# A change to a kernel

A Trainium2 kernel in raw Bass. Each change is traced through the code before it is run; then its result is given, and at the end why.

## The inputs

From the reference program:

~~~python
kernel_name = 'mk_adaln_d2_jaxref_r8_4f40ed'
~~~

The reference program's inputs, by name, type and shape:

~~~text
L0_attn_x: float32 [16, 512, 128]
L0_attn_w_attn: float32 [128, 384]
L0_attn_w_proj: float32 [128, 128]
L0_ffn_W_r: float32 [128, 128]
L0_ffn_W_k: float32 [128, 128]
L0_ffn_W_v: float32 [128, 128]
L0_ffn_mu_r: float32 [128]
L0_ffn_mu_k: float32 [128]
L0_c: float32 [16, 128]
L0_wmod: float32 [128, 768]
L1_attn_Wq: float32 [128, 128]
L1_attn_Wk: float32 [128, 128]
L1_attn_Wv: float32 [128, 128]
L1_attn_Wg: float32 [128, 128]
L1_attn_Wo: float32 [128, 128]
L1_attn_gn_w: float32 [128]
L1_attn_gn_b: float32 [128]
L1_ffn_Wqkv: float32 [384, 128]
L1_ffn_bqkv: float32 [384]
L1_ffn_Wo: float32 [128, 128]
L1_ffn_bo: float32 [128]
L1_ffn_g1: float32 [128]
L1_ffn_be1: float32 [128]
L1_ffn_g2: float32 [128]
L1_ffn_be2: float32 [128]
L1_ffn_Wg: float32 [8, 128]
L1_ffn_W1: float32 [8, 128, 512]
L1_ffn_b1: float32 [8, 512]
L1_ffn_W2: float32 [8, 512, 128]
L1_ffn_b2: float32 [8, 128]
L1_c: float32 [16, 128]
L1_wmod: float32 [128, 768]
~~~

## The kernel

This version passes the check below. Parts that the changes do not touch are left out, as marked.

~~~python
from contextlib import ExitStack
import concourse.bass as bass
from concourse import mybir
F32 = mybir.dt.float32
I32 = mybir.dt.int32
U32 = mybir.dt.uint32
ALU = mybir.AluOpType
ACT = mybir.ActivationFunctionType
AX = mybir.AxisListType
B, T, C = 16, 512, 128
P = 128
TPB = T // P
NT = B * TPB
H, D = 16, 8
# ... lines 15 to 26 left out
def wait(e, sem, value):
    if isinstance(value, int) and value <= 0:
        return
    e.wait_ge(sem, value)
def prologue(nc, A, K):
    with ExitStack() as ctx:
        sb = lambda n, s, d=F32: ctx.enter_context(nc.sbuf_tensor(n, s, d))
        sem = lambda n: ctx.enter_context(nc.semaphore(n))
# ... lines 35 to 60 left out
        def diagonals(e, g, done):
            if g >= 2:
                e.wait_ge(wg_ps, g - 1)
            e.tensor_tensor(diag[:, g % 2, :, :], K.ident[:, :].unsqueeze(1).to_broadcast([P, 4, P]),
                            gates[:, g // 4, 4 * (g % 4):4 * (g % 4) + 4].unsqueeze(2).to_broadcast([P, 4, P]),
                            ALU.mult).then_inc(done, 1)
        with nc.Block() as block:
            @block.sync
            def _(sp):
# ... lines 70 to 74 left out
                for g in range(4):
                    sp.dma_start(K.X[:, 16 * g:16 * g + 16, :],
# ... lines 77 to 85 left out
                sp.dma_start(K.blk[:, :, :], A["k_blk"].rearrange("p (h j) -> p h j", h=H)).then_inc(s_tab, 16)
# ... lines 87 to 90 left out
                sp.dma_start(bo_row[:, :], row(A["L1_ffn_bo"]).to_broadcast([P, P])).then_inc(s_v, 16)
# ... lines 92 to 153 left out
            def _(v):
# ... lines 155 to 159 left out
                def clamp(out, x, tmp):
                    link(v.scalar_tensor_tensor(out=tmp[0], in0=x, scalar=-1.0, in1=x, op0=ALU.mult, op1=ALU.max))
                    link(v.tensor_scalar(tmp[1], x, 0.0, 2.0, ALU.is_ge, ALU.mult))
                    link(v.tensor_scalar(tmp[0], tmp[0], GATE_MIN, None, ALU.max))
                    link(v.scalar_tensor_tensor(out=out, in0=tmp[1], scalar=-1.0, in1=tmp[0],
                                                op0=ALU.add, op1=ALU.mult))
                def x_stats(n):
                    if n % 16 == 0:
                        v.wait_ge(K.x_in[n // 16], 16)
                    tile_stats(v, K, K.X, n, stats)
# ... lines 170 to 172 left out
                v.tensor_copy(sc_rep[:, :, :], sc[:, 16:32].unsqueeze(1).to_broadcast([P, 8, 16])).then_inc(crep, 1)
# ... lines 174 to 177 left out
                for k in (CA0, CB0, CA1):
                    link(v.tensor_scalar(K.mod[:, k, :], K.mod[:, k, :], 1.0, None, ALU.add))
# ... lines 180 to 185 left out
                v.tensor_copy(bv_rep[:, :], K.cols[:, BV:BV + 1].to_broadcast([P, P])).then_inc(vrep, 1)
                v.wait_ge(tab_ps, 1)
                link(v.tensor_copy(K.tab[:, 0, :], ps[0][:, 0:P]))
                link(v.tensor_scalar(K.tab[:, 1, :], ps[0][:, P:2 * P], 1.0, None, ALU.add))
# ... lines 190 to 192 left out
                link(v.tensor_tensor(K.bo[:, :], ps[5][:, P:2 * P], bo_row[:, :], ALU.add))
def finish_stats_vector(v, K, var_ready, std_ready, rstd_ready, part=0, n=slice(0, NT)):
    mean0, m20, mean1, m21 = (K.bn[:, n, i] for i in (1, 2, 4, 5))
    v.tensor_tensor(K.diff[:, n], mean0, mean1, ALU.subtract).then_inc(var_ready, 1)
    v.tensor_tensor(K.var[:, n], m20, m21, ALU.add).then_inc(var_ready, 1)
    v.wait_ge(var_ready, 5 * part + 2)
    v.scalar_tensor_tensor(out=K.std[:, n], in0=K.diff[:, n], scalar=P / 4.0, in1=K.diff[:, n],
                           op0=ALU.mult, op1=ALU.mult).then_inc(var_ready, 1)
    v.wait_ge(var_ready, 5 * part + 3)
    v.tensor_tensor(K.var[:, n], K.var[:, n], K.std[:, n], ALU.add).then_inc(var_ready, 1)
    v.tensor_tensor(K.diff[:, n], mean0, mean1, ALU.add).then_inc(var_ready, 1)
    v.wait_ge(std_ready, part + 1)
    v.reciprocal(K.rstd[:, n], K.std[:, n]).then_inc(rstd_ready, 1)
    v.wait_ge(rstd_ready, 2 * part + 1)
    v.wait_ge(var_ready, 5 * part + 5)
    v.scalar_tensor_tensor(out=K.nmr[:, n], in0=K.diff[:, n], scalar=-0.5, in1=K.rstd[:, n],
                           op0=ALU.mult, op1=ALU.mult).then_inc(rstd_ready, 1)
def finish_stats_scalar(act, K, var_ready, std_ready, rstd_ready, part=0, n=slice(0, NT)):
    act.wait_ge(var_ready, 5 * part + 4)
    act.activation(K.std[:, n], K.var[:, n], ACT.Sqrt, bias=K.eps[:, 0:1], scale=1.0 / P).then_inc(std_ready, 1)
    act.wait_ge(rstd_ready, 2 * part + 2)
def tile_stats(v, K, x, n, done):
    v.bn_stats(K.bn[:, ds(n, 1), :].rearrange("p a f -> p (a f)"), x[:, ds(n, 1), :].rearrange("p a f -> p (a f)"))\
     .then_inc(done, 1)
def attention(nc, A, K, layer):
# ... lines 218 to 225 stand in the diff
        sem = lambda n: ctx.enter_context(nc.semaphore(f"a{layer}_{n}"))
        pb = lambda n: ctx.enter_context(nc.psum_tensor(f"a{layer}_{n}", [P, 512], F32))
        pS = [pb(f"pS{c}") for c in range(3)]
        pR, pT, pQ, pI, pO = pb("pR"), pb("pT"), pb("pQ"), pb("pI"), pb("pO")
        xn = sb("xn", [P, TPB, P])
# ... lines 231 to 242 stand in the diff
            ea = sb("ea", [P, 2, 2 * P])
            eb = sb("eb", [P, 2, 2 * P])
            den = sb("den", [P, H])
            wqkv = K.wqkv0[:, :]
        else:
            ra = sb("ra", [P, 2, 2 * P])
            rb = sb("rb", [P, 2, 2 * P])
            gate = sb("gate", [P, 2 * T])
            sq = sb("sq", [P, P])
            vs = sb("vs", [P, H])
            sd = sb("sd", [P, H])
# ... lines 254 to 260 stand in the diff
        gate_ps, gate_ready, rope_read, rope_b = sem("gate_ps"), sem("gate_ready"), sem("rope_read"), sem("rope_b")
        kv_ready, u_done, t_done, red_done = sem("kv_ready"), sem("u_done"), sem("t_done"), sem("red_done")
        p_done, r_ready, q_T, qT_ready = sem("p_done"), sem("r_ready"), sem("q_T"), sem("qT_ready")
        inter_ps, inter_ready = sem("inter_ps"), sem("inter_ready")
        den_done, rec_done, y_ready, y_T, yT_ready = (sem("den_done"), sem("rec_done"), sem("y_ready"),
                                                      sem("y_T"), sem("yT_ready"))
        aff_done, sq_done, var_done, sd_done = sem("aff_done"), sem("sq_done"), sem("var_done"), sem("sd_done")
        proj_ps, x_done, bn_done, x_out = sem("proj_ps"), sem("x_done"), sem("bn_done"), sem("x_out")
        gw_ready, gw_out = sem("gw_ready"), sem("gw_out")
        YT = P + H * J
        yT_read = yT_ready if layer == 0 else aff_done
        qk_free = qk_ready if layer == 0 else rope_read
        def tile(t, n):
            return t[:, ds(n, 1), :].rearrange("p a f -> p (a f)")
        def column(t, n):
            return t[:, ds(n, 1)]
        def near(b, t, d):
            if isinstance(b, int) and not 0 <= 4 * b + t + d < NT:
                return None
            return b + (t + d) // 4, (t + d) % 4
        def act_normalise(act, b, t):
            wait(act, xn_T, 4 * b - 3 + t)
            act.activation(xn[:, t, :], tile(K.X, 4 * b + t), ACT.Identity, bias=column(K.nmr, 4 * b + t),
                           scale=column(K.rstd, 4 * b + t)).then_inc(xn_ready, 1)
        def pe_transpose_x(pe, b):
            for t in range(TPB):
                pe.wait_ge(xn_ready, 4 * b + t + 1)
                if t == 0:
                    wait(pe, hT_ready if layer == 0 else gate_ready, b)
                pe.transpose(pT[:, t * P:(t + 1) * P], xn[:, t, :], K.ident[:, :]).then_inc(xn_T, 1)
        def act_modulate(act, b):
            act.wait_ge(xn_T, 4 * b + 4)
            wait(act, qkv_ps, 4 * b)
            if layer == 1:
# ... lines 295 to 297 left out
        def bank_of(b, t, start):
            return (pQ, pO, pI, pR)[t] if start else pQ
# ... lines 300 to 306 left out
        def act_qkv(act, b, t, start=False):
# ... lines 308 to 310 left out
            wait(act, kv_ready, m - 3)
            if t < 3:
                wait(act, p_done, 3 * b - 3 + t + 1)
            act.activation(vv[:, t, :, 0:D], pQ[:, 2 * P:3 * P].rearrange("p (h j) -> p h j", h=H),
                           ACT.Copy).then_inc(v_ready, 1)
            if layer == 0:
# ... lines 317 to 321 left out
        def slot_free(e, b, t):
            m = 4 * b + t
            wait(e, kv_ready, m - 3)
            wait(e, t_done, 3 * (m - 3))
# ... lines 326 to 329 left out
        def vec_qk(v, b, t, start=False):
            m = 4 * b + t
            pQ = bank_of(b, t, start)
            if layer == 0:
# ... lines 334 to 336 left out
                v.scalar_tensor_tensor(out=qk[:, t, :], in0=pQ[:, 0:2 * P], scalar=1.0, in1=eb[:, t % 2, :],
                                       op0=ALU.add, op1=ALU.max).then_inc(qk_ready, 1)
            else:
                v.wait_ge(v_ready, m + 1)
                wait(v, qk_ready, m - 1)
                v.tensor_tensor(ra[:, t % 2, :], pQ[:, 0:2 * P], K.rope_c[:, t, :], ALU.mult).then_inc(rope_b, 1)
                pv = pQ[:, 0:2 * P].rearrange("p (g u i) -> p g u i", u=2, i=D // 2)
                rv = rb[:, t % 2, :].rearrange("p (g u i) -> p g u i", u=2, i=D // 2)
                sv = K.rope_s[:, t, :].rearrange("p (g u i) -> p g u i", u=2, i=D // 2)
                v.tensor_tensor(rv[:, :, 0, :], pv[:, :, 1, :], sv[:, :, 0, :], ALU.mult).then_inc(rope_b, 1)
                v.tensor_tensor(rv[:, :, 1, :], pv[:, :, 0, :], sv[:, :, 1, :], ALU.mult).then_inc(rope_read, 1)
        def pool_rope(pool, b, t):
            m = 4 * b + t
            pool.wait_ge(rope_read, m + 1)
            pool.wait_ge(rope_b, 2 * m + 2)
            slot_free(pool, b, t)
            pool.tensor_tensor(qk[:, t, :], ra[:, t % 2, :], rb[:, t % 2, :], ALU.add).then_inc(qk_ready, 1)
        def pool_kv(pool, n, t):
            pool.wait_ge(qk_ready, n + 1)
# ... lines 356 to 367 stand in the diff
                          start=True, stop=True).then_inc(u_done, 1)
        def pe_inter(pe, b, t):
            pe.wait_ge(qT_ready, 3 * b + t)
            pe.wait_ge(r_ready, 3 * b + t)
            wait(pe, yT_read, 4 * b + t - 2)
            pe.matmul(pI[:, P:P + H * J], qT[:, :], R[:, :, :].rearrange("p h j -> p (h j)"),
                      start=True, stop=True).then_inc(inter_ps, 1)
        def pe_state_sum(pe, b, t):
            wait(pe, r_ready, 3 * b + t)
            pe.wait_ge(v_ready, 4 * b + t + 1)
            pe.matmul(pR[:, 0:H * J], qk[:, t, P:2 * P], vv[:, t, :, :].rearrange("p h j -> p (h j)"),
                      start=(t == 0), stop=True, skip_group_check=True).then_inc(p_done, 1)
        def pe_transpose_q(pe, b, t):
            pe.wait_ge(qk_ready, 4 * b + t + 1)
            wait(pe, inter_ready, 3 * b + t - 1)
            pe.transpose(pI[:, 0:P], qk[:, t, 0:P], K.ident[:, :]).then_inc(q_T, 1)
        def pe_transpose_y(pe, b, t):
            m = 4 * b + t
            pe.wait_ge(y_ready, m + 1)
            if t != 2 and near(b, t, 2):
                pe.wait_ge(inter_ready, 3 * b + (2, 3, None, 4)[t])
            else:
                wait(pe, yT_read, m)
            pe.transpose(pI[:, YT:YT + P], y[:, :], K.ident[:, :]).then_inc(y_T, 1)
        def pe_project(pe, b, t):
# ... lines 393 to 405 stand in the diff
            wait(act, inter_ps, 3 * b + t - 1)
            act.activation(qT[:, :], pI[:, 0:P], ACT.Copy).then_inc(qT_ready, 1)
        def act_yT(act, b, t):
            m = 4 * b + t
            act.wait_ge(y_T, m + 1)
            if layer == 0:
                wait(act, proj_ps, m)
                act.activation(yT[:, :], pI[:, YT:YT + P], ACT.Copy).then_inc(yT_ready, 1)
            else:
                wait(act, yT_ready, m)
                act.activation(yaff[:, :], pI[:, YT:YT + P], ACT.Identity, bias=K.cols[:, GN_B:GN_B + 1],
                               scale=K.cols[:, GN_W:GN_W + 1]).then_inc(aff_done, 1)
        def pool_gate(pool, b, t, half):
            m = 4 * b + t
            pool.wait_ge(aff_done, m + 1)
            pool.wait_ge(gate_ready, b + 1)
            wait(pool, proj_ps, m)
            pool.tensor_tensor(yT[:, :], yaff[:, :], gate[:, half * T + t * P:half * T + (t + 1) * P],
                               ALU.mult).then_inc(yT_ready, 1)
        def vec_products(v, b, t):
            n = 4 * b + t
            q = qk[:, t, 0:P].rearrange("p (h i) -> p h i", h=H)
# ... lines 428 to 461 stand in the diff
            v.tensor_scalar(den[:, :], nd[:, t % 2, :, D], EPS_DEN, None, ALU.add).then_inc(den_done, 1)
        def act_square(act, b, t):
            n = 4 * b + t
            act.wait_ge(red_done, n + 1)
            wait(act, var_done, n)
            act.activation(sq[:, :], nd[:, t % 2, :, :].rearrange("p h j -> p (h j)"), ACT.Square)\
               .then_inc(sq_done, 1)
        def act_sd(act, b, t):
            n = 4 * b + t
            act.wait_ge(var_done, n + 1)
            wait(act, rec_done, n)
            act.activation(sd[:, :], vs[:, :], ACT.Sqrt, bias=K.eps[:, 0:1], scale=1.0 / D).then_inc(sd_done, 1)
        def vec_var(v, n):
            v.wait_ge(sq_done, n + 1)
            wait(v, sd_done, n)
            v.tensor_reduce(vs[:, :], sq[:, :].rearrange("p (h j) -> p h j", h=H), AX.X, ALU.add)\
             .then_inc(var_done, 1)
        def vec_rec(v, n):
# ... lines 480 to 494 stand in the diff
            wait(v, x_done, m)
            x = tile(K.X, m)
            v.tensor_tensor(x, pO[:, 0:P], x, ALU.add).then_inc(x_done, 1)
        def act_gate(act, b, half):
            act.wait_ge(gate_ps, b + 1)
            wait(act, yT_ready, 4 * (b - 1))
            act.activation(gate[:, half * T:(half + 1) * T], pT[:, :], ACT.Silu).then_inc(gate_ready, 1)
        def pe_gate(pe, b):
            pe.wait_ge(hT_ready, b + 1)
            pe.matmul(pT[:, :], K.W[:, W_G1, :], hT[:, :], start=True, stop=True).then_inc(gate_ps, 1)
        def pe_batch(pe, b, last=False):
            for t in range(TPB):
                pe_states(pe, b, t)
# ... lines 508 to 515 left out
                if not last:
                    if layer == 1 and t == 1:
# ... lines 518 to 522 left out
                if t == 3 and not last and not (isinstance(b, int) and b == B - 2):
                    pe_transpose_x(pe, b + 2)
        def act_batch(act, b, half, last=False, more=True):
            for t in range(TPB):
# ... lines 527 to 534 left out
                if layer == 1 and near(b, t, -1):
# ... lines 536 to 540 left out
                if layer == 5 and t == 3 and more:
                    act_modulate(act, b + 2)
                if layer == 1:
# ... lines 544 to 547 left out
        def vec_batch(v, b, last=False):
            for t in range(TPB):
                before, out, done = near(b, t, -1), near(b, t, -3), near(b, t, -4)
                vec_products(v, b, t)
                if before:
                    vec_sum(v, *before)
                if layer == 0:
                    if t < 3:
                        vec_state(v, b, t)
                    if before:
                        vec_den(v, 4 * before[0] + before[1], before[1])
                if not last:
                    vec_qk(v, b + 1, t)
# ... lines 561 to 575 stand in the diff
        def pool_batch(pool, b, half, last=False):
            for t in range(TPB):
                if not (last and t == 3):
                    pool_kv(pool, 4 * b + t + 1, (t + 1) % 4)
                if layer == 1:
                    if near(b, t, -3):
# ... lines 582 to 588 stand in the diff
                pe_transpose_x(pe, 0)
                for t in range(TPB):
                    pe_qkv(pe, 0, t, start=True)
                if layer == 1:
                    pe_gate(pe, 0)
                pe_transpose_x(pe, 1)
                pe.wait_ge(v_ready, 4)
                pe.wait_ge(qk_free, 4)
                pe_batch(pe, 0)
                with pe.Fori(1, B - 2) as b:
                    pe_batch(pe, b)
                pe_batch(pe, B - 2)
                pe_batch(pe, B - 1, last=True)
# ... lines 602 to 607 left out
            def _(act):
# ... lines 609 to 617 left out
                if layer == 1:
# ... lines 619 to 626 left out
                if layer == 1:
                    act_square(act, B - 1, 3)
                act_yT(act, B - 1, 2)
                if layer == 1:
                    act_sd(act, B - 1, 3)
                act_yT(act, B - 1, 3)
            @block.vector
            def _(v):
                v.memset(vv[:, :, :, :], 1.0).then_inc(ones_set, 1)
                finish_stats_vector(v, K, var_ready, std_ready, rstd_ready)
                for t in range(TPB):
                    vec_qk(v, 0, t, start=True)
                vec_batch(v, 0)
                with v.Fori(1, B - 1) as b:
                    vec_batch(v, b)
                vec_batch(v, B - 1, last=True)
                vec_sum(v, B - 1, 3)
                if layer == 0:
# ... lines 645 to 653 stand in the diff
                    for n in range(NT - 4, NT):
                        tile_stats(v, K, K.X, n, bn_done)
            @block.gpsimd
            def _(pool):
                if layer == 1:
                    pool.tensor_tensor(K.gw[:, :], K.rows[:, 2, :], K.tab[:, 2, :], ALU.mult).then_inc(gw_ready, 1)
                    for t in range(3):
                        pool_rope(pool, 0, t)
                pool_kv(pool, 0, 0)
                pool_batch(pool, 0, 0)
                with pool.Fori(0, B // 2 - 1) as i:
                    pool_batch(pool, 2 * i + 1, 1)
                    pool_batch(pool, 2 * i + 2, 0)
                pool_batch(pool, B - 1, 1, last=True)
                if layer == 1:
# ... lines 669 to 671 left out
            def _(sp):
                if layer == 0:
                    row = lambda v: v.rearrange("(a n) -> a n", a=1)
                    sp.dma_start(K.rope_c[:, :, :], A["k_rope_c"].rearrange("(t p) n -> p t n", p=P)).then_inc(tab_in, 16)
                    sp.dma_start(K.rope_s[:, :, :], A["k_rope_s"].rearrange("(t p) n -> p t n", p=P)).then_inc(tab_in, 16)
                    sp.dma_start(K.smask[:, :], A["k_smask"]).then_inc(tab_in, 16)
                    for i, v in enumerate(("g1", "be1", "g2", "be2")):
                        sp.dma_start(K.rows[:, i, :], row(A["L1_ffn_" + v]).to_broadcast([P, P])).then_inc(tab_in, 16)
                    sp.dma_start(K.w1[:, :, 0:DF], A["L1_ffn_W1"].rearrange("e d f -> d e f")).then_inc(tab_in, 16)
                    sp.dma_start(K.w2[:, :, :, :], A["L1_ffn_W2"].rearrange("e (c p) f -> p e c f", p=P)).then_inc(tab_in, 16)
                    sp.wait_ge(tab_in, 9 * 16)
                if layer == 1:
                    sp.wait_ge(gw_ready, 1)
                    rows = A["ys"][1:1 + B * T, :].rearrange("(g n p) f -> g p n f", p=P, n=4)
                    for g in range(NT // 4):
                        sp.dma_start(rows[g][:, :, 2 * P:], K.gw[:, :].unsqueeze(1).to_broadcast([P, 4, P])).then_inc(gw_out, 16)
                    with sp.Fori(0, B) as b:
                        sp.wait_ge(x_done, 4 * b + 4)
                        sp.dma_start(A["xs"].rearrange("(t p b) f -> b p t f", p=P, t=TPB)[ds(b, 1), :, :, :]
                                     .rearrange("o p t f -> (o p) t f"), K.X[:, ds(4 * b, 4), :]).then_inc(x_out, 16)
                    sp.wait_ge(x_out, 16 * B)
                    sp.wait_ge(gw_out, 16 * (NT // 4))
def token_shift_ffn(nc, A, K):
    with ExitStack() as ctx:
        sb = lambda n, s, d=F32: ctx.enter_context(nc.sbuf_tensor(f"f_{n}", s, d))
        sem = lambda n: ctx.enter_context(nc.semaphore(f"f_{n}"))
        pb = lambda n: [ctx.enter_context(nc.psum_tensor(f"f_{n}{i}", [P, 512], F32)) for i in range(2)]
        pT, pK, pR, pV = pb("pT"), pb("pK"), pb("pR"), pb("pV")
# ... lines 700 to 708 left out
        def act_normalise(act, b):
            for t in range(TPB):
                wait(act, xn_T, 4 * b - 3 + t)
                act.activation(xn[:, t, :], K.X[:, ds(4 * b + t, 1), :].rearrange("p a f -> p (a f)"), ACT.Identity,
# ... lines 713 to 728 left out
        def vec_mix(v, b, p):
            v.wait_ge(d_ready, b + 1)
            wait(v, k_ps, b - 1)
            v.scalar_tensor_tensor(out=xk[:, p, :], in0=d[:, p, :], scalar=K.cols[:, MU_K:MU_K + 1],
                                   in1=h[:, p, 0:T], op0=ALU.mult, op1=ALU.add).then_inc(xk_ready, 1)
            wait(v, r_ps, b - 1)
            v.scalar_tensor_tensor(out=xr[:, p, :], in0=d[:, p, :], scalar=K.cols[:, MU_R:MU_R + 1],
                                   in1=h[:, p, 0:T], op0=ALU.mult, op1=ALU.add).then_inc(xr_ready, 1)
        def pe_kr(pe, b, p):
# ... lines 738 to 742 left out
            for t in range(TPB):
                mm = pe.matmul(pR[p][:, t * P:(t + 1) * P], xr[:, p, t * P:(t + 1) * P], K.W[:, W_RT, :],
# ... lines 745 to 754 left out
        def act_sigmoid(act, b, p):
            act.wait_ge(r_ps, b + 1)
            wait(act, vm_ready, b - 1)
            act.activation(sg[:, p, :], pR[p][:, :], ACT.Sigmoid).then_inc(sg_ready, 1)
# ... lines 759 to 765 left out
        def vec_gate(v, b, p):
# ... lines 767 to 769 left out
            v.tensor_tensor(vm[:, p, :], pV[p][:, :], sg[:, p, :], ALU.mult).then_inc(vm_ready, 1)
        def vec_stats(v, b):
            for t in range(TPB):
                tile_stats(v, K, K.X, 4 * b + t, bn_done)
        def vec_residual(v, b, p):
            v.wait_ge(vm_ready, b + 1)
            x = K.X[:, ds(4 * b, 4), :].rearrange("p a f -> p (a f)")
            v.tensor_tensor(x, vm[:, p, :], x, ALU.add).then_inc(x_done, 1)
        def there(b):
            return not isinstance(b, int) or 0 <= b < B
# ... lines 780 to 795 left out
        def vec_step(v, s, p):
# ... lines 797 to 802 left out
            if there(s - 1):
                vec_residual(v, s - 1, 1 - p)
# ... lines 805 to 843 left out
def attend_batches(nc, A, K):
    G = NT // 4
    with ExitStack() as ctx:
        sb = lambda n, s, d=F32: ctx.enter_context(nc.sbuf_tensor(f"m_{n}", s, d))
        sem = lambda n: ctx.enter_context(nc.semaphore(f"m_{n}"))
        pb = lambda n: ctx.enter_context(nc.psum_tensor(f"m_{n}", [P, 512], F32))
        pT, pq, pk, pv, pS, pO, pU = pb("pT"), pb("pq"), pb("pk"), pb("pv"), pb("pS"), pb("pO"), pb("pU")
        xn, h1, h = (sb(n, [P, 4, P]) for n in ("xn", "h1", "h"))
# ... lines 852 to 870 left out
        flat = lambda t: t[:, :, :].rearrange("p a b -> p (a b)")
        over = lambda row: row.unsqueeze(1).to_broadcast([P, 4, P])
        PARTS = [(-3, 0, 1), (-2, 1, 2), (-1, 2, 4), (0, 4, 6), (2, 6, 10), (5, 10, 16)]
        x_groups = {-3: [0], -2: [1], -1: [2, 3], 0: [4, 5], 1: [6, 7], 2: [8, 9], 3: [10, 11], 4: [12, 13], 5: [14, 15]}
        def act_xn(act, g):
            wait(act, h1_ready, g)
            for t in range(4):
                act.activation(xn[:, t, :], K.X[:, ds(4 * g + t, 1), :].rearrange("p a f -> p (a f)"), ACT.Identity,
                               bias=K.nmr[:, ds(4 * g + t, 1)], scale=K.rstd[:, ds(4 * g + t, 1)]).then_inc(xn_ready, 1)
        def pool_h(pool, g):
            pool.wait_ge(xn_ready, 4 * g + 4)
            wait(pool, h_ready, g)
            pool.tensor_tensor(h1[:, :, :], xn[:, :, :], over(K.tab[:, 1, :]), ALU.mult).then_inc(h1_ready, 1)
# ... lines 884 to 886 left out
            pool.tensor_tensor(h[:, :, :], h1[:, :, :], over(K.tab[:, 0, :]), ALU.add).then_inc(h_ready, 1)
        def pool_h3(pool, g):
            pool.wait_ge(h_ready, g + 1)
            pool.tensor_tensor(K.U[:, ds(4 * g, 4), :], h[:, :, :], over(K.bo[:, :]), ALU.add).then_inc(h3_ready, 1)
        def pool_xb(pool, g):
            pool.wait_ge(xn_ready, 4 * g + 4)
            x = K.X[:, ds(4 * g, 4), :]
            pool.tensor_tensor(x, x, over(gb[:, :]), ALU.add).then_inc(xb_ready, 1)
        def pool_shift(pool, g):
            pool.wait_ge(mx_ready, g + 1)
            wait(pool, ex_ready, g)
            pool.tensor_tensor(s2[:, :, :], sm[:, :, :], mx[:, :].unsqueeze(2).to_broadcast([P, 16, 32]),
# ... lines 899 to 930 left out
        def sp_kx(sp, g):
            sp.wait_ge(kc_ready, g + 1)
            wait(sp, s_ps, g - 1)
            for hd in range(FH):
                rows = slice(32 * hd, 32 * hd + 32)
                sp.dma_start(kx[rows, g % 2, hd, :], kc[rows, g % 2, :]).then_inc(kx_in[g % 2], 16)
        def act_v(act, g):
            act.wait_ge(v_ps, g + 1)
            wait(act, o_ps, g - 3)
            act.activation(flat(v_[:, g % 4, :, :]), pv[:, :], ACT.Copy).then_inc(v_ready, 1)
        def pe_scores(pe, g):
# ... lines 942 to 944 left out
            for t in range(4):
                for c in range(4):
                    at = t * P + 32 * c
                    mm = pe.matmul(pS[32 * c:32 * c + 32, t * P:(t + 1) * P].rearrange("p (h s) -> p h s", h=FH),
# ... lines 949 to 951 left out
        def vec_scores(v, g):
            v.wait_ge(s_ps, g + 1)
            wait(v, s2_ready, g)
            v.scalar_tensor_tensor(out=sm[:, :, :], in0=pS[:, :].rearrange("p (a s) -> p a s", s=32),
                                   scalar=float(FD) ** -0.5, in1=K.smask[:, :].unsqueeze(1).to_broadcast([P, 16, 32]),
                                   op0=ALU.mult, op1=ALU.add).then_inc(sm_ready, 1)
        def vec_max(v, g):
            v.wait_ge(sm_ready, g + 1)
            v.tensor_reduce(mx[:, :], sm[:, :, :], AX.X, ALU.max).then_inc(mx_ready, 1)
        def act_exp(act, g):
            act.wait_ge(s2_ready, g + 1)
            wait(act, pn_ready, g)
            act.activation(flat(ex), flat(s2), ACT.Exp).then_inc(ex_ready, 1)
        def vec_total(v, g):
            v.wait_ge(ex_ready, g + 1)
            wait(v, rc_ready, g)
            v.tensor_reduce(sm_sum[:, :], ex[:, :, :], AX.X, ALU.add).then_inc(sum_ready, 1)
        def vec_reciprocal(v, g):
            v.wait_ge(sum_ready, g + 1)
            wait(v, pn_ready, g)
            v.reciprocal(rc[:, :], sm_sum[:, :]).then_inc(rc_ready, 1)
        def vec_probs(v, g):
            v.wait_ge(rc_ready, g + 1)
            wait(v, pc_ready, g)
            v.tensor_tensor(pn[:, :, :], ex[:, :, :], rc[:, :].unsqueeze(2).to_broadcast([P, 16, 32]),
                            ALU.mult).then_inc(pn_ready, 1)
# ... lines 978 to 982 left out
        def sp_ax(sp, g):
            sp.wait_ge(pc_ready, g + 1)
            wait(sp, o_ps, g - 1)
            for c in range(4):
                rows = slice(32 * c, 32 * c + 32)
                sp.dma_start(ax[rows, g % 2, c, :], pc[rows, g % 2, :, :].rearrange("p a s -> p (a s)"))\
                  .then_inc(ax_in[g % 2], 16)
        def pe_values(pe, g):
# ... lines 991 to 993 left out
            for t in range(4):
                for hd in range(FH):
                    at = t * P + 32 * hd
                    mm = pe.matmul(pO[32 * hd:32 * hd + 32, t * P:(t + 1) * P].rearrange("p (c s) -> p c s", c=4),
# ... lines 998 to 1000 left out
        def act_o(act, g):
            act.wait_ge(o_ps, g + 1)
            wait(act, w_ps, g)
            act.activation(oT[:, :], pO[:, :], ACT.Copy).then_inc(oT_ready, 1)
# ... lines 1005 to 1011 left out
        def vec_u(v, g):
# ... lines 1013 to 1016 left out
            v.tensor_tensor(u, pU[:, :], u, ALU.add).then_inc(u_ready, 1)
# ... lines 1018 to 1072 left out
        def run(e, step, before={}):
            for s in range(-3, G + 3):
                if s in before:
                    before[s]()
                step(e, s)
        with nc.Block() as block:
            @block.sync
            def _(sp):
                xs = A["xs"].rearrange("(g n p) f -> g p n f", p=P, n=4)
                for g in range(G):
                    sp.dma_start(K.X[:, 4 * g:4 * g + 4, :], xs[g]).then_inc(x_in[g], 16)
                rows = A["ys"][1:1 + B * T, :].rearrange("(g n p) f -> g p n f", p=P, n=4)
                def sp_rows(sp, g):
                    sp.wait_ge(xb_ready, g + 1)
                    sp.dma_start(rows[g][:, :, P:2 * P], K.X[:, 4 * g:4 * g + 4, :]).then_inc(row_out, 16)
# ... lines 1088 to 1102 left out
            def _(act):
                act.wait_ge(zeroed, 2)
                run(act, act_step, before={k: lambda part=part, lo=lo, hi=hi: finish_stats_scalar(
# ... lines 1106 to 1108 left out
            def _(v):
                def x_stats(k):
                    for g in x_groups.get(k, []):
                        v.wait_ge(x_in[g], 16)
                        for n in range(4 * g, 4 * g + 4):
                            tile_stats(v, K, K.X, n, stats)
# ... lines 1115 to 1119 left out
                run(v, vec_step, before={k: lambda k=k: x_stats(k) for k in x_groups})
            @block.gpsimd
            def _(pool):
                pool.memset(kx[:, :, :, :], 0.0).then_inc(zeroed, 1)
                pool.memset(ax[:, :, :, :], 0.0).then_inc(zeroed, 1)
                pool.tensor_tensor(gb[:, :], K.rows[:, 3, :], K.tab[:, 2, :], ALU.mult).then_inc(gate_done, 1)
                pool.wait_ge(gate_done, 1)
                run(pool, pool_step)
def route(nc, A, K, row, row_z, expert):
    G = NT // 4
    with ExitStack() as ctx:
        sb = lambda n, s, d=F32: ctx.enter_context(nc.sbuf_tensor(f"r_{n}", s, d))
        sem = lambda n: ctx.enter_context(nc.semaphore(f"r_{n}"))
        pb = lambda n: ctx.enter_context(nc.psum_tensor(f"r_{n}", [P, 512], F32))
        pT, pL, pR, pC = [pb("pT0"), pb("pT1")], [pb("pL0"), pb("pL1")], pb("pR"), pb("pC")
        yn, y1, yb = (sb(n, [P, 2, 4, P]) for n in ("yn", "y1", "yb"))
        yT = sb("yT", [P, 2, 4 * P])
        logits = sb("logits", [P, NT, E])
        ustrict, tie, iota, ones = sb("ustrict", [P, P]), sb("tie", [P, E]), sb("iota", [P, P]), sb("ones", [P, P])
        best, first = sb("best", [P, NT]), sb("first", [P, NT])
        hot, work = sb("hot", [P, NT, E]), sb("work", [P, NT, E])
        total, upto = sb("total", [P, E, NT]), sb("upto", [P, E, NT])
        tiles, ends, base = sb("tiles", [P, E]), sb("ends", [P, E]), sb("base", [P, E])
        after = sb("after", [P, SLOTS, E])
        posf, expf = sb("posf", [P, NT]), sb("expf", [P, SLOTS])
        place, place_a, place_b = (sb(n, [P, NT], I32) for n in ("place", "place_a", "place_b"))
        a_of, b_of, ids = sb("a_of", [P, NT]), sb("b_of", [P, NT]), sb("ids", [P, NT])
        at_a, at_b = sb("at_a", [P, NT, SLOTS]), sb("at_b", [P, 2, 8, P])
# ... lines 1148 to 1153 left out
        tab_in, yn_ready, y1_ready, yb_ready, y_ready = (sem("tab_in"), sem("yn_ready"), sem("y1_ready"),
                                                         sem("yb_ready"), sem("y_ready"))
        y_T, yT_ready, l_ps, l_ready, chain, hot_ready, c_ps = (sem("y_T"), sem("yT_ready"), sem("l_ps"), sem("l_ready"),
                                                                sem("chain"), sem("hot_ready"), sem("c_ps"))
        over = lambda row: row.unsqueeze(1).to_broadcast([P, 4, P])
# ... lines 1159 to 1180 left out
        def vec_y(v, g, s):
            v.wait_ge(yn_ready, 4 * g + 4)
            wait(v, yb_ready, g - 1)
            wait(v, y_ready, g - 1)
            v.tensor_tensor(y1[:, s, :, :], yn[:, s, :, :], over(K.rows[:, 0, :]), ALU.mult).then_inc(y1_ready, 1)
            v.wait_ge(y1_ready, g + 1)
            wait(v, y_T, g - 1)
            v.tensor_tensor(yb[:, s, :, :], y1[:, s, :, :], over(K.rows[:, 1, :]), ALU.add).then_inc(yb_ready, 1)
# ... lines 1189 to 1192 left out
        def pool_y(pool, g, s):
            pool.wait_ge(y1_ready, g + 1)
            pool.tensor_tensor(K.U[:, ds(4 * g, 4), :], y1[:, s, :, :], over(K.rows[:, 1, :]), ALU.add)\
                .then_inc(y_ready, 1)
        def there(g):
            return not isinstance(g, int) or 0 <= g < G
# ... lines 1199 to 1221 left out
        with nc.Block() as block:
            @block.sync
            def _(sp):
                sp.dma_start(ustrict[:, :], A["k_ustrict"]).then_inc(tab_in, 16)
                sp.dma_start(tie[:, :], A["k_tie"]).then_inc(tab_in, 16)
                sp.dma_start(iota[:, :], A["k_iota"]).then_inc(tab_in, 16)
                sp.dma_start(K.w1[:, :, DF + FC:], A["L1_ffn_b2"].rearrange("(a e) f -> a e f", a=1)
                             .to_broadcast([P, E, P])).then_inc(tab_in, 16)
                sp.dma_start(ids[:, :], A["k_ids"]).then_inc(tab_in, 16)
                sp.wait_ge(zero_set, 1)
                sp.dma_start(A["ys"][0:1, :], zero_row[:, :]).then_inc(y_out, 16)
                rows = A["ys"][1:1 + B * T, :].rearrange("(g n p) f -> g p n f", p=P, n=4)
                with sp.Fori(0, G) as g:
                    sp.wait_ge(y_ready, g + 1)
                    sp.dma_start(rows[ds(g, 1), :, :, 0:P].rearrange("o p n f -> (o p) n f"), K.U[:, ds(4 * g, 4), :])\
                      .then_inc(y_out, 16)
                sp.wait_ge(y_out, 16 * (G + 1))
                sp.wait_ge(tab_in, 5 * 16)
# ... lines 1240 to 1246 left out
            def _(pe):
                run(pe, pe_step)
                pe.wait_ge(hot_ready, 1)
                pe.wait_ge(tab_in, 5 * 16)
                h = hot[:, :, :].rearrange("p n e -> p (n e)")
                pe.matmul(pR[:, :], ustrict[:, :], h, start=True, stop=True).then_inc(c_ps, 1)
                pe.matmul(pC[:, :], ones[:, :], h, start=True, stop=True).then_inc(c_ps, 1)
                for q in range(8):
                    pe.wait_ge(at_b_done, q + 1)
                    for n in range(8 * q, 8 * q + 8):
                        pe.wait_ge(at_a_done, n + 1)
                        mm = pe.matmul(pT[0][:, 0:SLOTS], at_b[:, q % 2, n % 8, :], at_a[:, n, :],
                                       start=(n == 0), stop=(n == NT - 1))
# ... lines 1260 to 1267 left out
            def _(v):
# ... lines 1269 to 1279 left out
                v.wait_ge(tab_in, 5 * 16)
                by_e = lambda t: t.unsqueeze(2).to_broadcast([P, NT, E])
                by_n = lambda t: t.unsqueeze(1).to_broadcast([P, NT, E])
                link(v.tensor_reduce(best[:, :], logits[:, :, :], AX.X, ALU.max))
                link(v.tensor_tensor(work[:, :, :], logits[:, :, :], by_e(best[:, :]), ALU.is_ge))
                link(v.tensor_tensor(hot[:, :, :], work[:, :, :], by_n(tie[:, :]), ALU.mult))
                link(v.tensor_reduce(first[:, :], hot[:, :, :], AX.X, ALU.max))
                link(v.tensor_tensor(work[:, :, :], by_n(tie[:, :]), by_e(first[:, :]), ALU.is_equal))
# ... lines 1288 to 1290 left out
                for e in range(E):
                    link(v.tensor_tensor_scan(upto[:, e, :], ones[:, 0:NT], total[:, e, :], 0.0, ALU.mult, ALU.add))
                w = work[:, :, :].rearrange("p n e -> p (n e)").rearrange("p (e n) -> p e n", e=E)
                link(v.tensor_scalar(expf[:, 0:NT], iota[:, 0:NT], float(P), None, ALU.mult))
                link(v.tensor_tensor(w, upto[:, :, NT - 1:NT].to_broadcast([P, E, NT]),
                                     expf[:, 0:NT].unsqueeze(1).to_broadcast([P, E, NT]), ALU.is_gt))
                link(v.tensor_reduce(tiles[:, :], w, AX.X, ALU.add))
                link(v.tensor_tensor_scan(ends[:, :], ones[:, 0:E], tiles[:, :], 0.0, ALU.mult, ALU.add))
                link(v.tensor_tensor(base[:, :], ends[:, :], tiles[:, :], ALU.subtract))
                link(v.tensor_scalar(base[:, :], base[:, :], float(P), None, ALU.mult))
                link(v.tensor_tensor(total[:, :, :], upto[:, :, :], total[:, :, :], ALU.subtract))
                link(v.tensor_tensor(total[:, :, :], total[:, :, :], base[:, :].unsqueeze(2).to_broadcast([P, E, NT]),
                                     ALU.add))
                link(v.tensor_tensor(work[:, :, :], pR[:, :].rearrange("p (n e) -> p n e", e=E),
                                     total[:, :, :].rearrange("p e n -> p n e"), ALU.add))
                link(v.tensor_tensor(work[:, :, :], work[:, :, :], hot[:, :, :], ALU.mult))
                link(v.tensor_reduce(posf[:, :], work[:, :, :], AX.X, ALU.add))
# ... lines 1308 to 1315 left out
                for q in range(8):
                    wait(v, row_ps, q - 1)
                    v.tensor_tensor(at_b[:, q % 2, :, :], b_of[:, 8 * q:8 * q + 8].unsqueeze(2).to_broadcast([P, 8, P]),
                                    iota[:, :].unsqueeze(1).to_broadcast([P, 8, P]), ALU.is_equal).then_inc(at_b_done, 1)
                    for n in range(8 * q, 8 * q + 8):
                        v.tensor_scalar(at_a[:, n, :], iota[:, 0:SLOTS], a_of[:, n:n + 1], ids[:, n:n + 1],
                                        ALU.is_equal, ALU.mult).then_inc(at_a_done, 1)
                link(v.tensor_tensor(after[:, :, :], ends[:, :].unsqueeze(1).to_broadcast([P, SLOTS, E]),
                                     iota[:, 0:SLOTS].unsqueeze(2).to_broadcast([P, SLOTS, E]), ALU.is_le))
                link(v.tensor_reduce(expf[:, :], after[:, :, :], AX.X, ALU.add))
# ... lines 1326 to 1338 left out
                link(v.tensor_tensor(rowf[:, :], at_batch[:, :], at_step[:, :], ALU.add))
                link(v.tensor_tensor(row_z[:, :], at_tile[:, :], rowf[:, :], ALU.add))
def experts(nc, A, K, out):
    with ExitStack() as ctx:
        sb = lambda n, s, d=F32: ctx.enter_context(nc.sbuf_tensor(f"e_{n}", s, d))
# ... lines 1344 to 1346 left out
def run_experts(nc, A, K, row, row_z, expert, out):
    ROWS = 12
    AHEAD = 7
    with ExitStack() as ctx:
        sb = lambda n, s, d=F32: ctx.enter_context(nc.sbuf_tensor(f"x_{n}", s, d))
        sem = lambda n: ctx.enter_context(nc.semaphore(f"x_{n}"))
        pb = lambda n: ctx.enter_context(nc.psum_tensor(f"x_{n}", [P, 512], F32))
# ... lines 1354 to 1358 left out
        sd, rs = sb("sd", [P, 4]), sb("rs", [P, 2, 4])
# ... lines 1360 to 1385 left out
        def pool_yb(pool, j):
# ... lines 1387 to 1389 left out
            pool.tensor_tensor(yb[:, j % 4, :], yl[:, j % ROWS, 0:P], w1[:, j % 4, DF + FC:], ALU.add).then_inc(yb_ready, 1)
# ... lines 1391 to 1406 left out
        def vec_h(v, j):
            v.wait_ge(h_ps, j + 1)
            wait(v, z_ps, j - 1)
            for c in range(2):
                a = v.tensor_scalar(hT[:, j % 2, half + c * P:half + (c + 1) * P], pB[j % 2][:, c * P:(c + 1) * P],
                                    w1[:, j % 4, DF + 2 + c:DF + 3 + c], 0.0, ALU.add, ALU.max)
# ... lines 1413 to 1421 left out
        def vec_u(v, j):
# ... lines 1423 to 1425 left out
            v.tensor_tensor(u[:, j % 8, :], pZ[j % 2][:, 0:P], yb[:, j % 4, :], ALU.add).then_inc(u_ready, 1)
# ... lines 1427 to 1436 left out
        def act_sd(act, r):
            act.wait_ge(mv_ready, 4 * r + 4)
            wait(act, rs_ready, r)
            act.activation(sd[:, :], mv[:, r % 2, :, 1], ACT.Sqrt, bias=K.eps[:, 0:1]).then_inc(sd_ready, 1)
        def vec_rs(v, r):
            v.wait_ge(sd_ready, r + 1)
            wait(v, o_ready, 4 * (r - 1))
            v.reciprocal(rs[:, r % 2, :], sd[:, :]).then_inc(rs_ready, 1)
        def vec_tm(v, j):
# ... lines 1446 to 1448 left out
            v.scalar_tensor_tensor(out=tm[:, j % 2, :], in0=u[:, j % 8, :], scalar=mv[:, r % 2, s, 0:1],
                                   in1=yl[:, j % ROWS, 2 * P:], op0=ALU.subtract, op1=ALU.mult).then_inc(tm_ready, 1)
        def vec_o(v, j):
# ... lines 1452 to 1456 left out
            v.scalar_tensor_tensor(out=o[:, s, :], in0=tm[:, j % 2, :], scalar=rs[:, r % 2, s:s + 1],
                                   in1=yl[:, j % ROWS, P:2 * P], op0=ALU.mult, op1=ALU.add).then_inc(o_ready, 1)
# ... lines 1459 to 1545 left out
def constants():
# ... lines 1547 to 1552 left out
    k["k_centre"] = (np.eye(P) - (i[:, None] // D == i[None, :] // D) / D).astype(np.float32)
    k["k_blk"] = np.repeat((i[:, None] // D == np.arange(H)[None, :]).astype(np.float32), 9, axis=1)
    inv = (np.float32(1.0) / np.float32(10000.0) ** (np.arange(0, D, 2, dtype=np.float32) / np.float32(D))).astype(np.float32)
# ... lines 1556 to 1558 left out
    sin[:, :D // 2] *= -1.0
    gam = 1.0 - 2.0 ** (-5.0 - np.arange(H))
    t = np.arange(T)[:, None, None]
    up = gam[None, :, None] ** t * D ** -0.5
    down = gam[None, :, None] ** (-t)
    for name, f in (("k_rope_c", cos), ("k_rope_s", sin)):
        q = (f[:, None, :] * up).reshape(T, P)
        kk = (f[:, None, :] * down).reshape(T, P)
        k[name] = np.concatenate([q, kk], axis=1).astype(np.float32)
# ... lines 1568 to 1571 left out
    k["k_ids"] = (1 + P * np.arange(NT)[None, :] + i[:, None]).astype(np.float32)
# ... lines 1573 to 1580 left out
def build(nc, A, out):
    K = Kept()
    with ExitStack() as ctx:
        sb = lambda n, s, d=F32: ctx.enter_context(nc.sbuf_tensor(n, s, d))
        sem = lambda n: ctx.enter_context(nc.semaphore(n))
        K.X = sb("X", [P, NT, P])
        K.bn, K.diff, K.var, K.std = sb("bn", [P, NT, 6]), sb("diff", [P, NT]), sb("var", [P, NT]), sb("std", [P, NT])
        K.rstd, K.nmr, K.eps = sb("rstd", [P, NT]), sb("nmr", [P, NT]), sb("eps", [P, 1])
# ... lines 1589 to 1592 left out
        K.bo, K.rows, K.smask = sb("bo", [P, P]), sb("rows", [P, 4, P]), sb("smask", [P, 32])
        K.w1, K.w2 = sb("w1", [P, E, DF + FC + P]), sb("w2", [P, E, FC, P])
        K.x_in = [sem(f"x_in{g}") for g in range(4)]
        with ExitStack() as early:
# ... lines 1597 to 1599 left out
            K.blk = sb2("blk", [P, H, 9])
# ... lines 1601 to 1606 left out
        K.U = sb("U", [P, NT, P])
# ... lines 1608 to 1620 left out
def kernel(**inputs):
# ... lines 1622 to 1626 left out
    for name in _INS:
        a = np.ascontiguousarray(inputs[name])
        arrays[f"in_{name}_dram"] = a
        A[name] = nc.dram_tensor(f"in_{name}_dram", a.shape, mybir.dt.from_np(a.dtype), kind="ExternalInput").ap()
    for name, a in constants().items():
        arrays[f"in_{name}_dram"] = a
        A[name] = nc.dram_tensor(f"in_{name}_dram", a.shape, mybir.dt.from_np(a.dtype), kind="ExternalInput").ap()
    A["xs"] = nc.dram_tensor("xs", (B * T, C), F32, kind="Internal").ap()
    A["ys"] = nc.dram_tensor("ys", (B * T + 1, 3 * C), F32, kind="Internal").ap()
# ... lines 1636 to 1639 left out
~~~

## The check

Each version is built for the chip and then run in the instruction-level simulator with its race detector on. The run must end, and the outputs must be finite and agree with the reference within bounds. A version can fail by a data race, a semaphore race, a deadlock, NaN or inf, wrong values, a read of memory that it has not written, or a refusal by the build. The simulator fills memory that was never written with NaN and refuses most reads of bytes that still belong to an earlier tile.

## Change 1, to the kernel above

~~~diff
--- before.py
+++ after.py
@@ -218,8 +218,6 @@
     J = 9 if layer == 0 else 8
     SC = D * J
     heads = [(0, 6), (6, 11), (11, 16)]
-    banks_halved = 3
-    HH = heads[banks_halved - 1][1]
     sh, scl = (SA0, CA0) if layer == 0 else (SA1, CA1)
     with ExitStack() as ctx:
         sb = lambda n, s, d=F32: ctx.enter_context(nc.sbuf_tensor(f"a{layer}_{n}", s, d))
@@ -231,12 +229,12 @@
         hT = sb("hT", [P, TPB * P])
         qk = sb("qk", [P, TPB, 2 * P])
         vv = sb("vv", [P, TPB, H, J])
-        kv = sb("kv", [P, 2, H, D, J])
-        tt = sb("tt", [P, 2, H, D + 1, J])
+        kv = sb("kv", [P, 2, H, J, D])
+        tt = sb("tt", [P, 2, H, J, D + 1])
         R = sb("R", [P, H, J])
         qT = sb("qT", [P, P])
         nd = sb("nd", [P, 2, H, J])
-        rec = sb("rec", [P, H])
+        rec = pO[:, 256:256 + H]
         y = sb("y", [P, P])
         yT = sb("yT", [P, P])
         if layer == 0:
@@ -254,7 +252,7 @@
             yaff = sb("yaff", [P, P])
             wqkv = K.W[:, W_Q1:W_V1 + 1, :].rearrange("p a b -> p (a b)")
         var_ready, std_ready, rstd_ready = sem("var"), sem("std"), sem("rstd")
-        half_done, tab_in = sem("half_done"), sem("tab_in")
+        tab_in = sem("tab_in")
         xn_ready, xn_T, hT_ready = sem("xn_ready"), sem("xn_T"), sem("hT_ready")
         qkv_ps, v_ready, e_ready, qk_ready = sem("qkv_ps"), sem("v_ready"), sem("e_ready"), sem("qk_ready")
         ones_set, relu_done = sem("ones_set"), sem("relu_done")
@@ -356,12 +354,12 @@
             pool.wait_ge(v_ready, n + 1)
             wait(pool, u_done, 3 * (n - 1))
             kk = qk[:, t, P:2 * P].rearrange("p (h i) -> p h i", h=H)
-            pool.tensor_tensor(kv[:, t % 2, :, :, :], kk.unsqueeze(3).to_broadcast([P, H, D, J]),
-                               vv[:, t, :, :].unsqueeze(2).to_broadcast([P, H, D, J]), ALU.mult).then_inc(kv_ready, 1)
+            pool.tensor_tensor(kv[:, t % 2, :, :, :], kk.unsqueeze(2).to_broadcast([P, H, J, D]),
+                               vv[:, t, :, :].unsqueeze(3).to_broadcast([P, H, J, D]), ALU.mult).then_inc(kv_ready, 1)
         def pe_states(pe, b, t):
             n = 4 * b + t
             pe.wait_ge(kv_ready, n + 1)
-            flat = kv[:, t % 2, :, :, :].rearrange("p h i j -> p (h i j)")
+            flat = kv[:, t % 2, :, :, :].rearrange("p h j i -> p (h j i)")
             for c, (h0, h1) in enumerate(heads):
                 wait(pe, t_done, 3 * (n - 1) + c + 1)
                 pe.matmul(pS[c][:, 0:(h1 - h0) * SC], K.utri[:, :], flat[:, h0 * SC:h1 * SC],
@@ -393,13 +391,14 @@
             m = 4 * b + t
             pe.wait_ge(yT_ready, m + 1)
             wait(pe, x_done, m)
+            pe.wait_ge(y_ready, NT if isinstance(b, int) and m == NT - 1 else m + 2)
             pe.matmul(pO[:, 0:P], yT[:, :], tile(K.wgate[:, 0 if layer == 0 else 2, :, :], b),
                       start=True, stop=True).then_inc(proj_ps, 1)
         def act_inter(act, b, t):
             n = 4 * b + t
             act.wait_ge(inter_ps, 3 * b + t)
             wait(act, red_done, n - 1)
-            act.activation(tt[:, t % 2, :, D, :], pI[:, P:P + H * J].rearrange("p (h j) -> p h j", h=H),
+            act.activation(tt[:, t % 2, :, :, D], pI[:, P:P + H * J].rearrange("p (h j) -> p h j", h=H),
                            ACT.Copy).then_inc(inter_ready, 1)
         def act_qT(act, b, t):
             act.wait_ge(q_T, 3 * b + t)
@@ -428,34 +427,24 @@
             wait(v, red_done, n - 1)
             for c, (h0, h1) in enumerate(heads):
                 v.wait_ge(u_done, 3 * n + c + 1)
-                v.tensor_tensor(tt[:, t % 2, h0:h1, 0:D, :],
-                                pS[c][:, 0:(h1 - h0) * SC].rearrange("p (h i j) -> p h i j", i=D, j=J),
-                                q[:, h0:h1, :].unsqueeze(3).to_broadcast([P, h1 - h0, D, J]),
+                v.tensor_tensor(tt[:, t % 2, h0:h1, :, 0:D],
+                                pS[c][:, 0:(h1 - h0) * SC].rearrange("p (h j i) -> p h j i", i=D, j=J),
+                                q[:, h0:h1, :].unsqueeze(2).to_broadcast([P, h1 - h0, J, D]),
                                 ALU.mult).then_inc(t_done, 1)
         def vec_state(v, b, t):
             v.wait_ge(p_done, 3 * b + t + 1)
             wait(v, inter_ps, 3 * b + t)
             v.tensor_tensor(R[:, :, :], pR[:, 0:H * J].rearrange("p (h j) -> p h j", h=H), K.blk[:, :, 0:J],
                             ALU.mult).then_inc(r_ready, 1)
-        def pool_halve(pool, b, t):
-            n = 4 * b + t
-            pool.wait_ge(t_done, 3 * n + banks_halved)
-            pool.tensor_tensor(tt[:, t % 2, 0:HH, D // 2:D, :], tt[:, t % 2, 0:HH, D // 2:D, :],
-                               tt[:, t % 2, 0:HH, 0:D // 2, :], ALU.add).then_inc(half_done, 1)
         def vec_sum(v, b, t):
             n = 4 * b + t
-            v.wait_ge(half_done, n + 1)
             v.wait_ge(t_done, 3 * n + 3)
             rows = D
             if t > 0:
                 v.wait_ge(inter_ready, 3 * b + t)
                 rows = D + 1
             wait(v, y_ready, n - 1)
-            for h0, h1, first in ((0, HH, D // 2), (HH, H, 0)):
-                if h0 < h1:
-                    red = v.tensor_reduce(nd[:, t % 2, h0:h1, :], tt[:, t % 2, h0:h1, first:rows, :]
-                                          .rearrange("p h i j -> p h j i"), AX.X, ALU.add)
-            red.then_inc(red_done, 1)
+            v.tensor_reduce(nd[:, t % 2, :, :], tt[:, t % 2, :, :, 0:rows], AX.X, ALU.add).then_inc(red_done, 1)
         def vec_den(v, n, t):
             v.wait_ge(red_done, n + 1)
             wait(v, rec_done, n)
@@ -480,15 +469,15 @@
             wait(v, y_ready, n)
             if layer == 0:
                 v.wait_ge(den_done, n + 1)
-                v.reciprocal(rec[:, :], den[:, :]).then_inc(rec_done, 1)
+                v.reciprocal(rec, den[:, :]).then_inc(rec_done, 1)
             else:
                 v.wait_ge(sd_done, n + 1)
-                v.reciprocal(rec[:, :], sd[:, :]).then_inc(rec_done, 1)
+                v.reciprocal(rec, sd[:, :]).then_inc(rec_done, 1)
         def vec_y(v, n, t):
             v.wait_ge(rec_done, n + 1)
             wait(v, y_T, n)
             v.tensor_tensor(y[:, :].rearrange("p (h j) -> p h j", h=H), nd[:, t % 2, :, 0:D],
-                            rec[:, :].unsqueeze(2).to_broadcast([P, H, D]), ALU.mult).then_inc(y_ready, 1)
+                            rec.unsqueeze(2).to_broadcast([P, H, D]), ALU.mult).then_inc(y_ready, 1)
         def vec_residual(v, b, t):
             m = 4 * b + t
             v.wait_ge(proj_ps, m + 1)
@@ -561,15 +550,12 @@
                 if before:
                     if layer == 1:
                         vec_var(v, 4 * before[0] + before[1])
-                    else:
-                        vec_rec(v, 4 * before[0] + before[1])
                 if layer == 1 and t < 3:
                     vec_state(v, b, t)
                 if out:
                     vec_residual(v, *out)
                 if before:
-                    if layer == 1:
-                        vec_rec(v, 4 * before[0] + before[1])
+                    vec_rec(v, 4 * before[0] + before[1])
                     vec_y(v, 4 * before[0] + before[1], before[1])
                 if layer == 0 and done:
                     tile_stats(v, K, K.X, 4 * done[0] + done[1], bn_done)
@@ -582,7 +568,6 @@
                         pool_gate(pool, *near(b, t, -3), half if t == 3 else 1 - half)
                     if near(b, t, 3):
                         pool_rope(pool, *near(b, t, 3))
-                pool_halve(pool, b, t)
         with nc.Block() as block:
             @block.tensor
             def _(pe):
@@ -645,9 +630,10 @@
                     vec_den(v, NT - 1, 3)
                 else:
                     vec_var(v, NT - 1)
+                vec_residual(v, B - 1, 1)
                 vec_rec(v, NT - 1)
                 vec_y(v, NT - 1, 3)
-                for t in (1, 2, 3):
+                for t in (2, 3):
                     vec_residual(v, B - 1, t)
                 v.wait_ge(x_done, NT)
                 if layer == 0:
~~~

### Trace

1. The diff, in order.
 - `banks_halved` and `HH` are removed.
 - `kv` and `tt` swap their last two axes: `[.., J, D]` and `[.., J, D + 1]`.
 - `rec` moves from SBUF to `pO[:, 256:256 + H]`, fp32 in PSUM.
 - `half_done` goes.
 - `pool_kv` and the `flat` view in `pe_states` take the new axis order.
 - `pe_project` gains a `y_ready` wait.
 - `act_inter` writes `tt[.., D]` on the last axis.
 - `vec_products` uses `(h j i)`; `pool_halve` goes; `vec_sum` becomes one reduce.
 - `vec_rec` and `vec_y` use the new `rec`.
 - In `vec_batch`, layer 0's `vec_rec` moves behind `vec_residual`.
 - The `pool_halve` call goes from `pool_batch`.
 - The vector tail puts residual 61 before rec 63.

2. Layouts. `kk.unsqueeze(2)` is `[P,H,1,D]` broadcast to `[P,H,J,D]`; `vv.unsqueeze(3)` is `[P,H,J,1]` to the same shape. Per head SC = D*J, 72 or 64 elements, so `flat[:, h0*SC:h1*SC]` still cuts at heads. The widest group is 6*72 = 432 fp32, inside a 512-column bank. `vec_products` reads the group as `(h j i)`, matching the write, and multiplies by q along i. `act_inter` puts `[P,H,J]` in column D. The reduce over `0:rows` on X gives `[P,H,J]`, equal to `nd`'s slice. For t = 0 rows is D = 8, so the stale column 8 is not read. The arithmetic is the same sum.

3. The waits that went with `pool_halve`. Could `vec_sum` read `tt` early? It keeps `v.wait_ge(t_done, 3 * n + 3)` and, for t > 0, `inter_ready >= 3b + t`. Could `tt[t%2]` be overwritten early? Products n waits `red_done, n - 1`, so sum n-2 is complete; `act_inter` has the same wait. `kv` reuse rests on `u_done, 3 * (n - 1)` in `pool_kv`: tile n waits for states n-2, the previous user of the slot. Nothing printed waits on `half_done` any more.

4. Operands of `rec`. VectorE writes PSUM as fp32, which is legal. `vec_y` takes `nd` from SBUF and `rec` from PSUM: one tensor input from PSUM, within the Trainium skill's limit in "PSUM — Partial Sum Buffer". `pO` is allocated above the assignment. Each `vec_y` follows `v.wait_ge(rec_done, n + 1)`, so the bytes are written first.

5. Does PE's `pO[:, 0:P]` matmul collide with `rec` in the same bank? The same page says a TensorE write and a VectorE access in one bank and quadrant collide even at disjoint columns. Project m waits `y_ready >= m + 2`, hence `vec_y(m+1)` has completed, and rec m+1 before it. The next access is rec m+2, in vector iteration n = m+3. There `vec_residual(m)` comes first and waits `proj_ps >= m + 1`; rec m+2 stands behind that wait on the same queue.

6. First trips. n = 1: rec 0, y 0. n = 2: rec 1, y 1, `y_ready` = 2. Project 0 may run. n = 3: residual 0 waits `proj_ps` 1, then rec 2, y 2, `y_ready` = 3. Project 1 additionally needs `x_done` 1, so residual 0's read of `pO` is done. Middle, m = 20: project needs y 21 and `x_done` 20 (residual 19, done in iteration 22 ahead of y 21). Rec 22 is in iteration 23 behind residual 20. Both sides hold.

7. Last trips. Iteration 63: residual 60, rec 62, y 62, `y_ready` = 63. Project 61 needs 63. The tail then runs residual 61 (`proj_ps` 62), rec 63, y 63, giving 64. Project 62 needs 64; project 63 would need 65, but the new line substitutes NT = 64 for integer b and m = 63. The vector then runs residuals 62 and 63 with no later rec. The tail move is what closes project 61 against rec 63.

8. The start uses `bank_of`: tile 1 goes to `pO` with 384 columns, and ACT reads columns 256:384 for v. Can rec 0 overwrite these? Rec 0 comes after products 1, which waits `u_done` for states 1; states 1 waits `kv_ready` 2, and `pool_kv(1)` waits `v_ready` 2. ACT's read is complete, and so is the PE write. The vector's own read of tile 1 is consumed in `qk_ready` 2, also waited for by `pool_kv(1)`.

9. Does a start matmul damage `rec`? `first_mm` clears bits, not data, and by step 5 no projection falls between rec and its read. VectorE writes do not touch the bits, and each projection is a single matmul with `start=True`.

10. Deadlock. Project m now needs y m+1, in vector iteration m+2. That iteration needs states m+2, the q/k of tile m+6, residual m-1 and `y_T >= m + 1`. None is project m itself. PE must issue its iteration m+2 work before project m. The place of `pe_project` in `pe_batch` is in lines left out. Printed hints: `pe_transpose_y` at t = 0 waits `inter_ready` 3b + 2, i.e. tile m+2, and `pool_gate` for layer 1 is called with `near(b, t, -3)`, as is the residual. These fit a projection three tiles back, where vector iteration m+2 is already supplied.

11. ACT in that chain. Layer 0's `act_yT(m)` waits `proj_ps` m, hence project m-1, hence y m, an iteration earlier. Layer 1's waits gate m-1, which waits project m-2. Neither turns back to y m+1. At the tail, y 63 needs `y_T` 63, that is transpose 62, whose `y_ready` 63 is met before rec 63; project 61 needs yT 61 only. Project 62 waiting for y 63 closes once transpose 62 has been issued.

12. Layer 0's later `vec_rec`. It still waits `den_done, n + 1` and `y_ready, n`; `vec_den` of the next tile waits `rec_done, n`, reached in the previous iteration. Vector order den, residual, rec, y has no backward wait.

13. Weighing. No printed line gives a fault. The riskiest access is `rec` in the projection bank; `pe.wait_ge(y_ready, ... m + 2)` closes one side and the residual ahead of `vec_rec` the other. What remains is the hidden issue place of the projection, where a hang is possible but the printed offsets speak against it. The forecast is a pass.

Verdict before the run: it passes the check (chance of passing: 86 in 100).

### Result

The version passed the check. It also gave the right result on a Trainium2 chip.

## Why change 1 passed

A near version failed with a data race:

~~~text
PsumBankConflict: PSUM bank conflict (core 0): DVE WRITE(a0_pR) and the earlier PE WRITE(a0_pR) both use PSUM bank 3, partitions 0-31, and nothing orders them: the earlier instruction is PE instruction #102 and engine DVE is only synchronized with PE instructions through #96.
Prior Instruction I-455 :  PE Matmult wait:S[a0_v_ready]>=3 out=[dt.float32@a0_pR_set:[[512, 128], [1, 144]]] in=[dt.float32@a0_vv_set+288:[[576, 128], [1, 144]], dt.float32@a0_qk_set+640:[[1024, 128], [1, 128]]] start_tensor_calc=False stop_tensor_calc=True tile_size=(128, 128) tile_position=(0, 0)  update:S[a0_p_done]++1
[cut]
~~~

From that version to this one:

~~~diff
--- before.py
+++ after.py
@@ -235,5 +235,5 @@
         qT = sb("qT", [P, P])
         nd = sb("nd", [P, 2, H, J])
-        rec = pR[:, 256:256 + H]
+        rec = pO[:, 256:256 + H]
         y = sb("y", [P, P])
         yT = sb("yT", [P, P])
@@ -392,4 +392,5 @@
             pe.wait_ge(yT_ready, m + 1)
             wait(pe, x_done, m)
+            pe.wait_ge(y_ready, NT if isinstance(b, int) and m == NT - 1 else m + 2)
             pe.matmul(pO[:, 0:P], yT[:, :], tile(K.wgate[:, 0 if layer == 0 else 2, :, :], b),
                       start=True, stop=True).then_inc(proj_ps, 1)
@@ -550,6 +551,4 @@
                     if layer == 1:
                         vec_var(v, 4 * before[0] + before[1])
-                    else:
-                        vec_rec(v, 4 * before[0] + before[1])
                 if layer == 1 and t < 3:
                     vec_state(v, b, t)
@@ -557,6 +556,5 @@
                     vec_residual(v, *out)
                 if before:
-                    if layer == 1:
-                        vec_rec(v, 4 * before[0] + before[1])
+                    vec_rec(v, 4 * before[0] + before[1])
                     vec_y(v, 4 * before[0] + before[1], before[1])
                 if layer == 0 and done:
@@ -633,7 +631,8 @@
                 else:
                     vec_var(v, NT - 1)
+                vec_residual(v, B - 1, 1)
                 vec_rec(v, NT - 1)
                 vec_y(v, NT - 1, 3)
-                for t in (1, 2, 3):
+                for t in (2, 3):
                     vec_residual(v, B - 1, t)
                 v.wait_ge(x_done, NT)
~~~

`rec` now shares a bank with the projection's `pO[:, 0:P]`. The Trainium skill's PSUM page says that different columns of one bank and quadrant still collide, so each TensorE write must be ordered against each VectorE access.

Two sides hold. `pe.wait_ge(y_ready, ... m + 2)` keeps project m behind rec m+1 and its read in `vec_y`. Rec m+2 follows residual m on the vector queue, and that residual waits `proj_ps >= m + 1`. This second side needs `vec_rec` behind `vec_residual` in layer 0 as well, and at the tail `vec_residual(v, B - 1, 1)` ahead of rec 63.

The near version kept `rec` in `pR`. Its message names PE's write of `a0_pR` waiting `v_ready` >= 3, with output of 144 columns: the state sum of tile 2. That matmul waits `r_ready` 2, which `vec_state` of tile 1 supplies, so it may start as soon as that is done. The DVE write is likely rec 0, issued later in the same vector iteration, with no wait between it and that matmul. The new version takes `rec` out of that bank and gives `pO` the two-way order. The rule comes from the message and the skill page, the waits from the code.

The trace in hindsight. The forecast was right. Steps 5 to 7 decided it: they close both directions between projection and `rec`, the tail included. Step 11 is false where it says "project 61 needs yT 61 only": `pe_project` also waits `x_done` 61 and `y_ready` 63. Both are reached in vector iteration 63, after residual 60 and y 62, so the conclusion stands. Steps 10 and 13 rested on the left-out place of `pe_project` in `pe_batch`; the pass settles that no hang arises there. Step 8 leans on a start-up path whose `act_qkv` head is left out; no conflict arose there.

To carry over. When a small vector buffer moves into a PSUM bank that TensorE also writes, check both directions for every tile: the matmul behind the last read of the buffer, and the next write of the buffer behind that matmul, the last tiles included.
